# A change to a kernel

A Trainium2 kernel in raw Bass. Each change is traced through the code before it is run; then its result is given, and at the end why.

## The kernel

This version passes the check below. Parts that the changes do not touch are left out, as marked.

~~~python
from contextlib import ExitStack
import numpy as np
import concourse.bass as bass
from concourse import mybir
F32 = mybir.dt.float32
F16 = mybir.dt.float16
I32 = mybir.dt.int32
ACT = mybir.ActivationFunctionType
ALU = mybir.AluOpType
P = 128
H_SCALE = 2.0 ** 8
W_SCALE = 2.0 ** 7
G_SCALE = H_SCALE * W_SCALE
EPS = 1e-5
LO = 32
WARM = 6
GATE_I, GATE_F, GATE_G, GATE_O = range(4)
BANKS = ((GATE_I, GATE_F), (GATE_G, GATE_O))
def build_program(nc, x, src, rel, turned_x, src_by_step, step_columns, src_cols, rel_cols, dst_cols, norm_cols,
                  turned_wih, turned_whh, turned_lin, bih, bhh, bl, rgcn_w, out):
    N, C = x.shape
    E = src.shape[0]
    T = E // N
    NR = rgcn_w.shape[0]
    K = N // P
    G = 4 * C
    HN = N // 2
    UN = 4
    IT = (T - 1) // UN
    SPAN = (T - 1) // 2
    DIRECT = (1, 1 + SPAN)
    DEEP = 5
    RUNS = (SPAN - 1) // DEEP
    SLOTS = DEEP * K
    fetched = [(l, t) for l in range(2) for t in range(1, T) if t not in DIRECT]
    TILES = E // P
    BATCH = 4
    FIRST = BATCH
# ... lines 39 to 42 left out
    NM, NG, NPE = len(order), seen["G"], seen["P"]
    ET = TILES // NM
    PT = ET * NPE + FIRST
    GT = ET * NG
    MS = NM // 2
    GB = NG // 2
    NB = NR * K
    assert C == P and (T - 1) % UN == 0 and RUNS * DEEP == SPAN - 1 and TILES == PT + GT and N == G and MS + FIRST <= 2 * SLOTS
    gate_table = [nc.dram_tensor(f"gate_table{l}", (N, 2 * G), F16, kind="Internal").ap() for l in range(2)]
    msg_table = nc.dram_tensor("msg_table", (N, NR * C), F32, kind="Internal").ap()
    msg_rows = msg_table.rearrange("n (r c) -> (n r) c", c=C)
    code_table = nc.dram_tensor("code_table", (PT, P), F16, kind="Internal").ap()
    with ExitStack() as ctx:
        early = ctx.enter_context(ExitStack())
        def sb_early(name, shape, dt):
            return early.enter_context(nc.sbuf_tensor(name, shape, dt))
        def sb(name, shape, dt):
            return ctx.enter_context(nc.sbuf_tensor(name, shape, dt))
        def sem(name):
            return ctx.enter_context(nc.semaphore(name))
        def pair(name):
            return [sem(f"{name}_{h}") for h in range(2)]
        gates = ctx.enter_context(nc.psum_tensor("gates", [P, 2, 2, 2 * HN], F32))
        work = ctx.enter_context(nc.psum_tensor("work", [P, 4, 512], F32))
        gate_bank = [gates[:, b // 2, b % 2, :] for b in range(4)]
        table_bank = [[gate_bank[2], gate_bank[3], work[:, 2, :], work[:, 3, :]],
                      [work[:, 0, :], work[:, 1, :], work[:, 3, :], gate_bank[2]]]
        sum_bank = [work[:, b, 0:HN] for b in (3, 2)]
        whhT = [sb_early(f"whhT{l}", [P, G], F32) for l in range(2)]
        lin_in = sb_early("lin_in", [P, 4, C], F32)
        src0_in = sb_early("src0_in", [P, N], I32)
        src_direct = sb_early("src_direct", [P, 2, N], I32)
        src_direct16 = sb_early("src_direct16", [P, 2, N], F16)
        bias_in = sb_early("bias_in", [1, 2, 2, G], F32)
        bias_sum = sb_early("bias_sum", [1, 2, G], F32)
        early.close()
        code_onehot = sb("code_onehot", [P, 2, NB, BATCH * P], F16)
        msg_hi = sb("msg_hi", [P, MS + FIRST, C], F16)
        x_nodes = sb("x_nodes", [P, K, C], F32)
        bias_parts = sb("bias_parts", [LO + 1, 2, G], F16)
        bl1_col = sb("bl1_col", [P, 1], F32)
        bl2_row = sb("bl2_row", [1, C], F32)
        rgcn_sb = sb("rgcn_sb", [P, NR, C], F32)
        src_steps = sb("src_steps", [P, T, K], I32)
        src_edges = sb("src_edges", [P, GT], I32)
        rel_edges = sb("rel_edges", [P, GT], I32)
        msg_index = sb("msg_index", [P, GT], I32)
        src_tiles = sb("src_tiles", [PT, P], I32)
        rel_tiles = sb("rel_tiles", [PT, P], I32)
        code_tiles = sb("code_tiles", [PT, P], F16)
        dst_edges = sb("dst_edges", [P, TILES], I32)
        norm_edges = sb("norm_edges", [P, TILES], F32)
        dst_f = sb("dst_f", [P, TILES], F32)
        ident = sb("ident", [P, P], F32)
        ident_scaled = sb("ident_scaled", [P, P], F16)
        ones_row = sb("ones_row", [1, P], F32)
        ones16 = sb("ones16", [LO + 1, P], F16)
        zeros16 = sb("zeros16", [P, 512], F16)
        node_iota_i = sb("node_iota_i", [P, N], I32)
        node_iota = sb("node_iota", [P, N], F16)
        block_iota_i = sb("block_iota_i", [P, NB], I32)
        block_iota = sb("block_iota", [P, NB], F32)
        xT = sb("xT", [P, N], F32)
        wihT = [sb(f"wihT{l}", [P, G], F32) for l in range(2)]
        whh_hi = [sb(f"whh_hi{l}", [P, G], F16) for l in range(2)]
        whh_lo = [sb(f"whh_lo{l}", [P, G], F16) for l in range(2)]
        linT = sb("linT", [P, 4, C], F32)
        src0_row = sb("src0_row", [P, N], F16)
        src_onehot = sb("src_onehot", [P, 3, K, N], F16)
        table_sb = sb("table_sb", [P, K, 2, G], F16)
# ... lines 113 to 120 left out
        h_full = sb("h_full", [P, 2, HN], F32)
        h_hi = sb("h_hi", [P, 2, HN], F16)
        h_lo = sb("h_lo", [P, 2, HN], F16)
        h1T = sb("h1T", [P, N], F32)
        y = sb("y", [P, K, C], F32)
        stats = sb("stats", [P, K, 6], F32)
        mean_var = sb("mean_var", [P, K, 2], F32)
        var_eps = sb("var_eps", [P, K], F32)
        std = sb("std", [P, K], F32)
        rstd = sb("rstd", [P, K], F32)
        x2 = sb("x2", [P, K, C], F32)
        x2T = sb("x2T", [P, N], F32)
        table2_sb = sb("table2_sb", [P, K, NR * C], F32)
        table2_hi = sb("table2_hi", [P, K, NR * C], F16)
        table2_lo = sb("table2_lo", [P, K, NR * C], F16)
        edge_rows = sb("edge_rows", [P, NG, C], F32)
        msg_lo = sb("msg_lo", [P, MS + FIRST, C], F16)
        dst_onehot = [rows[:, s // 2, s % 2, :] for s in range(MS + FIRST)]
        code = sb("code", [P, (PT + BATCH) * P], F16)
        aggT = sb("aggT", [P, N], F32)
        result = sb("result", [P, K, C], F32)
        x_loaded = sem("x_loaded")
# ... lines 143 to 148 left out
        bl_loaded = sem("bl_loaded")
        rgcn_loaded = sem("rgcn_loaded")
        nodes_loaded = sem("nodes_loaded")
# ... lines 152 to 178 left out
        o_ready = pair("o_ready")
# ... lines 180 to 184 left out
        h_lo_ready = pair("h_lo_ready")
        sage_done = sem("sage_done")
        h1T_ready = sem("h1T_ready")
        ln = sem("ln")
        ln_std = sem("ln_std")
        x2_ready = sem("x2_ready")
        x2_turned = sem("x2_turned")
        x2T_ready = sem("x2T_ready")
        msg_projected = sem("msg_projected")
        msg_taken = sem("msg_taken")
        msg_stored = sem("msg_stored")
        table2_hi_ready = sem("table2_hi_ready")
        table2_lo_ready = sem("table2_lo_ready")
        edge_rows_in = [sem(f"edge_rows_in{s}") for s in range(NG)]
# ... lines 199 to 205 left out
        agg_turned = sem("agg_turned")
        result_ready = sem("result_ready")
        result_stored = sem("result_stored")
        def edge_column(i, m):
            by_pe, n = order[m]
            return bass.ds(i * NPE + (FIRST + n) if by_pe else i * NG + (PT + n), 1)
        def unscaled(by_pe, n):
            return gate_bank[n % 4][:, 0:C] if by_pe else edge_rows[:, n, :]
        def steps_done(l, t):
            return l * T + t + 1
        def store_half(engine, h):
            engine.wait_ge(result_ready, 2 * (h + 1))
            engine.dma_start(out[h * HN:(h + 1) * HN, :].rearrange("(k p) c -> p k c", p=P),
                             result[:, 2 * h:2 * (h + 1), :]).then_inc(result_stored, 16)
        block = ctx.enter_context(nc.Block())
        @block.sync
        def _(sp):
            def store_chunk(l, k):
                sp.wait_ge(table_lo, l * K + k + 1)
                sp.dma_start(gate_table[l][k * P:(k + 1) * P, :],
                             table_sb[:, k, :, :].rearrange("p a g -> p (a g)")).then_inc(table_stored, 16)
            sp.dma_start(xT[:, :], turned_x).then_inc(x_loaded, 16)
            sp.dma_start(src0_in[:, :], src_by_step[0, :].partition_broadcast(P)).then_inc(src0_loaded, 16)
            sp.dma_start(bias_in[:, 0, 0, :], bih[0].rearrange("(a g) -> a g", a=1)).then_inc(bias_loaded[0], 16)
            sp.dma_start(src_steps[:, :, :], step_columns).then_inc(src_loaded, 16)
            sp.dma_start(whhT[0][:, :], turned_whh[0]).then_inc(whh_loaded[0], 16)
            sp.dma_start(lin_in[:, :, :], turned_lin).then_inc(lin_loaded, 16)
            for e, t in enumerate(DIRECT):
                sp.dma_start(src_direct[:, e, :], src_by_step[t, :].partition_broadcast(P)
                             ).then_inc(src_direct_loaded, 16)
            sp.dma_start(wihT[1][:, :], turned_wih[1]).then_inc(wih_loaded[1], 16)
            sp.dma_start(whhT[1][:, :], turned_whh[1]).then_inc(whh_loaded[1], 16)
            sp.dma_start(bias_in[:, 1, 0, :], bih[1].rearrange("(a g) -> a g", a=1)).then_inc(bias_loaded[1], 16)
            sp.dma_start(bias_in[:, 1, 1, :], bhh[1].rearrange("(a g) -> a g", a=1)).then_inc(bias_loaded[1], 16)
            sp.dma_start(bl1_col[:, :], bl[0].rearrange("(p a) -> p a", a=1)).then_inc(bl_loaded, 16)
            sp.dma_start(bl2_row[:, :], bl[1].rearrange("(a c) -> a c", a=1)).then_inc(bl_loaded, 16)
            for k in range(K):
                store_chunk(0, k)
            sp.dma_start(rgcn_sb[:, :, :], rgcn_w.rearrange("r i o -> i r o")).then_inc(rgcn_loaded, 16)
            sp.dma_start(x_nodes[:, :, :], x.rearrange("(k p) c -> p k c", p=P)).then_inc(nodes_loaded, 16)
            for buf, a in ((src_tiles, src), (rel_tiles, rel)):
                sp.dma_start(buf[:, :], a[0:PT * P].rearrange("(t p) -> t p", p=P)).then_inc(edges_loaded, 16)
            for buf, a in ((src_edges, src_cols[:, PT:]), (rel_edges, rel_cols[:, PT:]),
                           (dst_edges, dst_cols), (norm_edges, norm_cols)):
                sp.dma_start(buf[:, :], a).then_inc(edges_loaded, 16)
            sp.wait_ge(code_computed, 1)
            sp.dma_start(code_table, code_tiles[:, :]).then_inc(code_stored, 16)
            sp.wait_ge(code_stored, 16)
            sp.wait_ge(h_full_ready[0], T // 2)
            for t in range(0, PT, BATCH):
                sp.dma_start(code[:, t * P:(t + BATCH) * P],
                             code_table[t:t + BATCH, :].rearrange("t p -> (t p)").partition_broadcast(P)
                             ).then_inc(code_loaded, 16)
            for k in range(K):
                store_chunk(1, k)
            for k in range(K):
                sp.wait_ge(msg_taken, k + 1)
                sp.dma_start(msg_table[k * P:(k + 1) * P, :], table2_sb[:, k, :]).then_inc(msg_stored, 16)
            store_half(sp, 0)
            sp.wait_ge(result_stored, 32)
        @block.gpsimd
        def _(pool):
            pool.memset(ident[:, :], 0.0).then_inc(ident_ready, 1)
            pool.wait_ge(ident_ready, 1)
            pool.affine_select(out=ident[:, :], in_=ident[:, :], compare_op=ALU.not_equal, fill=1.0, base=0,
                               pattern=[[-1, P]], channel_multiplier=1).then_inc(ident_ready, 1)
            pool.iota(node_iota_i[:, :], pattern=[[1, N]], base=0, channel_multiplier=0).then_inc(iota_ready, 1)
            pool.iota(block_iota_i[:, :], pattern=[[P, NB]], base=0, channel_multiplier=1).then_inc(iota_ready, 1)
            pool.wait_ge(iota_ready, 2)
            pool.tensor_copy(block_iota[:, :], block_iota_i[:, :]).then_inc(iota_ready, 1)
            pool.wait_ge(src_loaded, 16)
            for turn, (l, t) in enumerate(fetched):
                j = turn % DEEP
                if turn == 0 or fetched[turn - 1][0] != l:
                    pool.wait_ge(table_stored, 16 * K * (l + 1))
                if turn >= DEEP:
                    pool.wait_ge(gates1[1], steps_done(*fetched[turn - DEEP]))
                for k in range(K):
                    pool.indirect_dma_start(
                        rows[:, j * K + k, :, :].rearrange("p a g -> p (a g)"), None, gate_table[l],
                        bass.IndirectOffsetOnAxis(src_steps[:, t, k:k + 1], axis=0)
                        ).then_inc(rows_in[j * K + k], 16)
            pool.wait_ge(edge_ready, 2)
            pool.wait_ge(msg_stored, 16 * K)
            position = [m for m, (by_pe, _) in enumerate(order) if not by_pe]
            for i in range(ET):
                for n in range(NG):
                    if i > 0:
                        pool.wait_ge(msg_lo_ready, (i - 1) * NM + FIRST + position[n] + 1)
                    pool.indirect_dma_start(
                        edge_rows[:, n, :], None, msg_rows,
                        bass.IndirectOffsetOnAxis(msg_index[:, i * NG + n:i * NG + n + 1], axis=0)
                        ).then_inc(edge_rows_in[n], 16)
        @block.scalar
        def _(act):
# ... lines 301 to 303 left out
            def table_parts(l):
                if l == 1:
                    act.wait_ge(table_stored, 16 * K)
                for k in range(K):
                    act.wait_ge(projected, l * K + k + 1)
                    act.activation(table_sb[:, k, 0, :], table_bank[l][k], ACT.Copy).then_inc(table_hi, 1)
            table_parts(0)
            def tanh_of_cell(h, counted):
                act.wait_ge(c_ready[h], counted)
                act.activation(tanh_c[:, h, :], cell[:, h, :], ACT.Tanh).then_inc(tanh_ready[h], 1)
            def high_of_h(h, counted):
                act.wait_ge(h_full_ready[h], counted)
                act.activation(h_hi[:, h, :], h_full[:, h, :], ACT.Copy).then_inc(h_hi_ready[h], 1)
            def gates_i_f(h, counted, scale):
                act.wait_ge(gates0[h], counted)
                act.activation(act_if[:, h, :], gates[:, h, 0, :], ACT.Sigmoid, scale=scale).then_inc(if_ready[h], 1)
            def gate_g(h, counted, scale):
                act.wait_ge(gates1[h], counted)
                act.activation(act_g[:, h, :], gates[:, h, 1, 0:HN], ACT.Tanh, scale=scale).then_inc(g_ready[h], 1)
            def gate_o(h, scale):
                act.activation(act_o[:, h, :], gates[:, h, 1, HN:], ACT.Sigmoid, scale=scale).then_inc(o_ready[h], 1)
            for l in range(2):
                gates_i_f(0, l * T + 1, 1.0)
# ... lines 327 to 330 left out
                if l == 0:
                    act.wait_ge(lin_loaded, 16)
                    for a, scale in enumerate((1 / H_SCALE, 1.0) * 2):
                        act.activation(linT[:, a, :], lin_in[:, a, :], ACT.Copy, scale=scale).then_inc(lin_ready, 1)
                gates_i_f(1, l * T + 1, 1.0)
                gate_g(1, l * T + 1, 1.0)
# ... lines 337 to 350 left out
                        tanh_of_cell(1, now)
                def sage_relu(h):
                    act.wait_ge(sage_done, h + 1)
                    act.activation(h1T[:, h * HN:(h + 1) * HN], work[:, 2, h * HN:(h + 1) * HN], ACT.Relu,
                                   bias=bl1_col[:, :]).then_inc(h1T_ready, 1)
                if l == 0:
                    act.wait_ge(bl_loaded, 32)
                    sage_relu(0)
                    sage_relu(1)
                    table_parts(1)
            act.preload_act_table(ACT.Sqrt)
            def norm_std(which):
                act.wait_ge(ln, which * (2 * K + 4) + 2 * K + 3)
                act.activation(std[:, :], var_eps[:, :], ACT.Sqrt).then_inc(ln_std, 1)
            norm_std(0)
            for k in range(K):
                act.wait_ge(x2_turned, k + 1)
                act.activation(x2T[:, k * P:(k + 1) * P], work[:, k, 0:P], ACT.Copy).then_inc(x2T_ready, 1)
            for k in range(0, K, 2):
                act.wait_ge(msg_projected, k + 1)
                if k >= 2:
                    act.wait_ge(msg_taken, k)
                act.activation(table2_sb[:, k, :], gate_bank[k][:, 0:NR * C], ACT.Copy).then_inc(msg_taken, 1)
            for k in range(K):
                act.wait_ge(msg_taken, k + 1)
                act.activation(table2_hi[:, k, :], table2_sb[:, k, :], ACT.Copy).then_inc(table2_hi_ready, 1)
            def message_hi(slot, column, tile):
                act.activation(msg_hi[:, slot, :], unscaled(*tile), ACT.Copy,
                               scale=norm_edges[:, column]).then_inc(msg_hi_ready, 1)
            for n in range(FIRST):
                act.wait_ge(pe_gathered, n + 1)
# ... lines 382 to 397 left out
        def _(dve):
            def split_whh(l):
                dve.wait_ge(whh_loaded[l], 16)
                dve.tensor_scalar(whh_hi[l][:, :], whhT[l][:, :], W_SCALE, None,
                                  op0=ALU.mult).then_inc(whh_ready, 1)
                dve.wait_ge(whh_ready, 2 * l + 1)
                dve.scalar_tensor_tensor(whh_lo[l][:, :], whhT[l][:, :], W_SCALE, whh_hi[l][:, :],
                                         op0=ALU.mult, op1=ALU.subtract).then_inc(whh_ready, 1)
            def table_parts(l):
                for k in range(K):
                    dve.wait_ge(table_hi, l * K + k + 1)
                    dve.tensor_tensor(table_sb[:, k, 1, :], table_bank[l][k], table_sb[:, k, 0, :],
                                      ALU.subtract).then_inc(table_lo, 1)
            def split_bias(l):
                dve.wait_ge(bias_loaded[l], 32)
                dve.tensor_tensor(bias_sum[:, l, :], bias_in[:, l, 0, :], bias_in[:, l, 1, :],
                                  ALU.add).then_inc(bias_ready, 1)
                dve.wait_ge(bias_zeroed, 1)
                dve.wait_ge(bias_ready, 3 * l + 1)
                dve.tensor_copy(bias_parts[0:1, l, :], bias_sum[:, l, :]).then_inc(bias_ready, 1)
                dve.wait_ge(bias_ready, 3 * l + 2)
                dve.tensor_tensor(bias_parts[LO:LO + 1, l, :], bias_sum[:, l, :], bias_parts[0:1, l, :],
                                  ALU.subtract).then_inc(bias_ready, 1)
            dve.memset(zeros16[:, :], 0.0).then_inc(warm_ready, 1)
            dve.memset(ones16[:, :], 1.0)
            dve.memset(bias_parts[:, :, :], 0.0).then_inc(bias_zeroed, 1)
            dve.memset(ones_row[:, :], 1.0)
            split_bias(0)
            dve.wait_ge(src0_loaded, 16)
            dve.tensor_copy(src0_row[:, :], src0_in[:, :]).then_inc(src0_row_ready, 1)
            dve.wait_ge(iota_ready, 3)
            dve.wait_ge(src0_row_ready, 1)
            for b in range(K):
                dve.tensor_scalar(src_onehot[:, 0, b, :], src0_row[:, :], block_iota[:, b:b + 1], None,
                                  op0=ALU.is_equal).then_inc(src0_ready, 1)
            dve.wait_ge(ident_ready, 2)
            dve.tensor_scalar(ident_scaled[:, :], ident[:, :], G_SCALE, None, op0=ALU.mult).then_inc(ident16_ready, 1)
            table_parts(0)
            def direct_onehot(e):
                for b in range(K):
                    ins = dve.tensor_scalar(src_onehot[:, 1 + e, b, :], src_direct16[:, e, :], block_iota[:, b:b + 1],
                                            G_SCALE, op0=ALU.is_equal, op1=ALU.mult)
                ins.then_inc(direct_ready[e], 1)
# ... lines 441 to 444 left out
            def prepare_edges():
                dve.tensor_copy(node_iota[:, :], node_iota_i[:, :])
                dve.memset(code[:, PT * P:], 0.0)
                dve.wait_ge(edges_loaded, 96)
                dve.scalar_tensor_tensor(code_tiles[:, :], rel_tiles[:, :], float(N), src_tiles[:, :],
                                         op0=ALU.mult, op1=ALU.add).then_inc(code_computed, 1)
                dve.tensor_copy(dst_f[:, :], dst_edges[:, :]).then_inc(edge_ready, 1)
                dve.scalar_tensor_tensor(msg_index[:, :], src_edges[:, :], float(NR), rel_edges[:, :],
                                         op0=ALU.mult, op1=ALU.add).then_inc(edge_ready, 1)
            def build_code(edges, buffer, b):
                dve.tensor_scalar(code_onehot[:, buffer, b, :], code[:, edges], block_iota[:, b:b + 1], None,
                                  op0=ALU.is_equal).then_inc(code_onehot_ready, 1)
            def new_h(h, counted):
                dve.wait_ge(tanh_ready[h], counted)
                dve.scalar_tensor_tensor(h_full[:, h, :], act_o[:, h, :], H_SCALE, tanh_c[:, h, :],
                                         op0=ALU.mult, op1=ALU.mult).then_inc(h_full_ready[h], 1)
            def low_of_h(h, counted):
                dve.wait_ge(h_hi_ready[h], counted)
                dve.tensor_tensor(h_lo[:, h, :], h_full[:, h, :], h_hi[:, h, :], ALU.subtract
                                  ).then_inc(h_lo_ready[h], 1)
            def first_cell(h):
                dve.wait_ge(g_ready[h], l * T + 1)
                dve.tensor_tensor(cell[:, h, :], act_if[:, h, 0:HN], act_g[:, h, :], ALU.mult).then_inc(c_ready[h], 1)
            def build_codes(blocks):
                if l == 1:
                    for b in blocks:
                        build_code(slice(0, BATCH * P), 0, b)
            for l in range(2):
# ... lines 473 to 479 left out
                    split_whh(0)
                    split_bias(1)
                low_of_h(0, l * T + 1)
                build_codes(range(8, NB))
                first_cell(1)
                new_h(1, l * T + 1)
                if l == 0:
                    split_whh(1)
                    prepare_edges()
                    direct_onehot(1)
                def products(h):
                    dve.wait_ge(if_ready[h], now)
                    dve.tensor_tensor(prod_fc[:, h, :], act_if[:, h, HN:], cell[:, h, :], ALU.mult)
                    dve.wait_ge(g_ready[h], now)
                    dve.tensor_tensor(prod_ig[:, h, :], act_if[:, h, 0:HN], act_g[:, h, :], ALU.mult
                                      ).then_inc(ig_ready[h], 1)
                def new_cell(h):
                    dve.wait_ge(ig_ready[h], step)
                    dve.tensor_tensor(cell[:, h, :], prod_ig[:, h, :], prod_fc[:, h, :], ALU.add
                                      ).then_inc(c_ready[h], 1)
# ... lines 500 to 511 left out
                if l == 0:
                    table_parts(1)
            steps = [0]
            def link(ins):
                steps[0] += 1
                ins.then_inc(ln, 1)
            def layer_norm(which, summed, first, residual, dest, ready):
                for h in range(2):
                    chunks = (2 * h, 2 * h + 1)
                    dve.wait_ge(summed, first + h)
                    link(dve.tensor_tensor(y[:, 2 * h:2 * (h + 1), :], sum_bank[h].rearrange("p (k c) -> p k c", k=2),
                                           residual[:, 2 * h:2 * (h + 1), :], ALU.add))
                    dve.wait_ge(ln, steps[0])
                    for k in chunks:
                        link(dve.bn_stats(stats[:, k, :], y[:, k, :]))
                    for k in chunks:
                        dve.wait_ge(ln, steps[0] - 1)
                        link(dve.bn_aggr(mean_var[:, k, :], stats[:, k, :]))
                dve.wait_ge(ln, steps[0])
                link(dve.tensor_scalar(var_eps[:, :], mean_var[:, :, 1], EPS, None, op0=ALU.add))
                dve.wait_ge(ln_std, which + 1)
                link(dve.reciprocal(rstd[:, :], std[:, :]))
                dve.wait_ge(ln, steps[0])
                for k in range(K):
                    dve.tensor_scalar(dest[:, k, :], y[:, k, :], mean_var[:, k, 0:1], rstd[:, k:k + 1],
                                      op0=ALU.subtract, op1=ALU.mult).then_inc(ready, 1)
            dve.wait_ge(nodes_loaded, 16)
            layer_norm(0, sage_done, 3, x_nodes, x2, x2_ready)
            for k in range(1, K, 2):
                dve.wait_ge(msg_projected, k + 1)
                dve.wait_ge(msg_taken, k)
                dve.tensor_copy(table2_sb[:, k, :], gate_bank[k][:, 0:NR * C]).then_inc(msg_taken, 1)
            for k in range(K):
                dve.wait_ge(table2_hi_ready, k + 1)
                dve.tensor_tensor(table2_lo[:, k, :], table2_sb[:, k, :], table2_hi[:, k, :],
                                  ALU.subtract).then_inc(table2_lo_ready, 1)
            def onehot_of_destination(slot, column):
                dve.tensor_scalar(dst_onehot[slot], node_iota[:, :], dst_f[:, column], None,
                                  op0=ALU.is_equal).then_inc(onehot_ready, 1)
            def message_lo(slot, column, tile):
                dve.scalar_tensor_tensor(msg_lo[:, slot, :], unscaled(*tile), norm_edges[:, column],
                                         msg_hi[:, slot, :], op0=ALU.mult, op1=ALU.subtract
                                         ).then_inc(msg_lo_ready, 1)
            for n in range(FIRST):
# ... lines 556 to 566 left out
                    message_lo(m % MS, edge_column(i, m), tile)
                    half, b = m // MS, m % MS
                    if b == 0:
                        dve.wait_ge(pe_gathered, i * NPE + (half + 1) * BATCH)
                    if b < NB:
                        build_code(bass.ds(i * (NPE * P) + (half + 2) * BATCH * P, BATCH * P), half, b)
            layer_norm(1, agg_turned, 1, x2, result, result_ready)
        @block.tensor
        def _(pe):
            def add_bias(l, k, first=False, last=False):
                return pe.matmul(table_bank[l][k], ones16[:, :], bias_parts[:, l, :], start=first, stop=last,
                                 skip_group_check=True)
            def project(l, inT, k, first=False, last=False):
                return pe.matmul(table_bank[l][k], inT[:, k * P:(k + 1) * P], wihT[l][:, :], start=first, stop=last,
                                 skip_group_check=True)
            def keep_warm(bank, n):
                for _ in range(n):
                    pe.matmul(bank, zeros16[:, 0:P], zeros16[:, :], start=True, stop=True)
            pe.wait_ge(warm_ready, 1)
            keep_warm(work[:, 0, :], WARM)
            def step0_gates(l, h, blocks):
                for k in blocks:
                    for b in range(2):
                        for q, gate in enumerate(BANKS[b]):
                            for part in range(2):
                                mm = pe.matmul(gates[:, h, b, q * HN:(q + 1) * HN],
                                               table_sb[:, k, part, gate * P:(gate + 1) * P],
                                               src_onehot[:, 0, k, h * HN:(h + 1) * HN],
                                               start=(k == 0 and q == 0 and part == 0),
                                               stop=(k == K - 1 and q == 1 and part == 1), skip_group_check=True)
                        if k == K - 1:
                            mm.then_inc((gates0, gates1)[b][h], 1)
            pe.wait_ge(x_loaded, 16)
            pe.wait_ge(wih_loaded[0], 16)
            for k in range(K):
                project(0, xT, k, first=True)
                pe.wait_ge(bias_ready, 3)
                add_bias(0, k, last=True).then_inc(projected, 1)
            pe.wait_ge(src0_ready, K)
            for k in range(K):
                pe.wait_ge(table_lo, k + 1)
                step0_gates(0, 0, (k,))
            step0_gates(0, 1, range(K))
            pe.wait_ge(ident16_ready, 1)
            pe.wait_ge(whh_ready, 2)
            pe.wait_ge(lin_ready, 4)
            pe.matmul(work[:, 2, :], linT[:, 1, :], xT[:, :], start=True, stop=False, skip_group_check=True)
            for l in range(2):
                hi, lo = whh_hi[l], whh_lo[l]
                def input_part(h, b):
                    for q, gate in enumerate(BANKS[b]):
                        for k in range(2):
                            for part in range(2):
                                mm = pe.matmul(gates[:, h, b, q * HN + k * P:q * HN + (k + 1) * P],
                                               rows[:, j * K + 2 * h + k, part, gate * P:(gate + 1) * P],
                                               ident_scaled[:, :], start=(q == 0 and k == 0 and part == 0),
                                               stop=False, skip_group_check=True)
                    return mm
                def products(h, b, weights, state, last=False):
                    for q, gate in enumerate(BANKS[b]):
                        for w in weights:
                            mm = pe.matmul(gates[:, h, b, q * HN:(q + 1) * HN], w[:, gate * P:(gate + 1) * P],
                                           state[:, h, :], start=False, stop=last and q == 1,
                                           skip_group_check=True)
                    return mm
                def recurrent(h, split):
                    pe.wait_ge(h_hi_ready[h], split)
                    products(h, 0, (hi, lo), h_hi)
                    pe.wait_ge(h_lo_ready[h], split)
                    products(h, 0, (hi,), h_lo, True).then_inc(gates0[h], 1)
                    products(h, 1, (hi, lo), h_hi)
                    products(h, 1, (hi,), h_lo, True).then_inc(gates1[h], 1)
                def direct_part(e, h, b):
                    for k in range(K):
                        for q, gate in enumerate(BANKS[b]):
                            for part in range(2):
                                pe.matmul(gates[:, h, b, q * HN:(q + 1) * HN],
                                          table_sb[:, k, part, gate * P:(gate + 1) * P],
                                          src_onehot[:, 1 + e, k, h * HN:(h + 1) * HN],
                                          start=(k == 0 and q == 0 and part == 0), stop=False, skip_group_check=True)
                for e, t in enumerate(DIRECT):
                    pe.wait_ge(direct_ready[e], 1)
                    for h in range(2):
                        pe.wait_ge(if_ready[h], l * T + t)
                        direct_part(e, h, 0)
                        pe.wait_ge(o_ready[h], l * T + t)
                        direct_part(e, h, 1)
                    for h in range(2):
                        recurrent(h, l * (T - h) + t)
                    with pe.Fori(0, RUNS) as i:
                        for j in range(DEEP):
                            before = i * DEEP + (l * T + t + j + 1)
                            for h in range(2):
# ... lines 660 to 662 left out
                                input_part(h, 0)
                                pe.wait_ge(o_ready[h], before)
                                input_part(h, 1)
                            for h in range(2):
                                recurrent(h, i * DEEP + (l * (T - h) + t + j + 1))
                def sage_node_major(h):
                    pe.wait_ge(h_full_ready[h], T * (l + 1))
                    for k in range(2):
                        mm = pe.matmul(sum_bank[h][:, k * P:(k + 1) * P], h_full[:, h, k * P:(k + 1) * P],
                                       linT[:, 2, :], start=False, stop=(k == 1), skip_group_check=True)
                    mm.then_inc(sage_done, 1)
                def sage_turned(h):
                    pe.wait_ge(h_full_ready[h], T * (l + 1))
                    pe.matmul(work[:, 2, h * HN:(h + 1) * HN], linT[:, 0, :], h_full[:, h, :], start=False, stop=True,
                              skip_group_check=True).then_inc(sage_done, 1)
                if l == 0:
                    pe.wait_ge(whh_ready, 4)
                    pe.wait_ge(bias_ready, 6)
# ... lines 681 to 684 left out
                    sage_turned(0)
                    pe.wait_ge(o_ready[1], T)
                    add_bias(1, K - 1, first=True)
                    pe.wait_ge(h1T_ready, 1)
                    project(1, h1T, 0, last=True).then_inc(projected, 1)
                    sage_turned(1)
                    project(1, h1T, 1, last=True).then_inc(projected, 1)
                    pe.wait_ge(h1T_ready, 2)
                    project(1, h1T, 2, last=True).then_inc(projected, 1)
                    project(1, h1T, 3, last=True).then_inc(projected, 1)
                    for k in range(K):
                        pe.wait_ge(table_lo, K + k + 1)
                        step0_gates(1, 0, (k,))
                    step0_gates(1, 1, range(K))
                    pe.wait_ge(bl_loaded, 32)
                    for k in range(K):
                        o = sum_bank[k // 2][:, k % 2 * P:(k % 2 + 1) * P]
                        pe.matmul(o, h1T[:, k * P:(k + 1) * P], linT[:, 3, :], start=(k % 2 == 0), stop=False,
                                  skip_group_check=True)
                        pe.matmul(o, ones_row[:, :], bl2_row[:, :], start=False, stop=False,
                                  skip_group_check=True)
                else:
                    keep_warm(work[:, 0, :], WARM)
                    sage_node_major(0)
                    keep_warm(work[:, 0, :], 2)
                    sage_node_major(1)
                    keep_warm(work[:, 0, :], 10)
            for k in range(K):
                pe.wait_ge(x2_ready, k + 1)
                pe.transpose(work[:, k, 0:P], x2[:, k, :], ident[:, :]).then_inc(x2_turned, 1)
            pe.wait_ge(rgcn_loaded, 16)
            for k in range(K):
                pe.wait_ge(x2T_ready, k + 1)
                pe.matmul(gate_bank[k][:, 0:NR * C], x2T[:, k * P:(k + 1) * P],
                          rgcn_sb[:, :, :].rearrange("p r c -> p (r c)"), start=True, stop=True).then_inc(msg_projected, 1)
            pe.sem_inc(msg_free, MS)
            pe.matmul(work[:, 1, :], zeros16[:, 0:P], zeros16[:, :], start=True, stop=False, skip_group_check=True)
            keep_warm(work[:, 0, :], 2 * WARM)
            pe.wait_ge(table2_lo_ready, K)
            def gather(buffer, n):
                for b in range(NB):
                    r, k = divmod(b, K)
                    for part, table in enumerate((table2_hi, table2_lo)):
                        mm = pe.matmul(gate_bank[n % 4][:, 0:C],
                                       code_onehot[:, buffer, b, n % BATCH * P:(n % BATCH + 1) * P],
                                       table[:, k, r * C:(r + 1) * C], start=(b == 0 and part == 0),
                                       stop=(b == NB - 1 and part == 1))
                mm.then_inc(pe_gathered, 1)
            def add_message(slot, hi_count, lo_count):
                pe.wait_ge(onehot_ready, hi_count)
                pe.wait_ge(msg_hi_ready, hi_count)
                pe.matmul(work[:, 1, :], msg_hi[:, slot, :], dst_onehot[slot], start=False, stop=False,
                          skip_group_check=True)
                pe.wait_ge(msg_lo_ready, lo_count)
                pe.matmul(work[:, 1, :], msg_lo[:, slot, :], dst_onehot[slot], start=False, stop=False,
                          skip_group_check=True).then_inc(msg_free, 1)
            pe.wait_ge(code_onehot_ready, NB)
            for n in range(FIRST - 1):
# ... lines 743 to 755 left out
            for h in range(2):
                pe.wait_ge(aggT_ready, h + 1)
                for k in range(2):
                    mm = pe.transpose(sum_bank[h][:, k * P:(k + 1) * P], aggT[:, h * HN + k * P:h * HN + (k + 1) * P],
                                      ident[:, :])
                mm.then_inc(agg_turned, 1)
_LSTM = ["wih", "whh", "bih", "bhh", "wl", "bl", "wr"]
_INS = (["x", "src", "dst", "edge_type_3", "edge_weight"]
# ... lines 764 to 777 left out
def kernel(**inputs):
# ... lines 779 to 782 left out
    for name in _INS:
        a = np.ascontiguousarray(inputs[name])
        arrays[f"in_{name}"] = a
        aps[name] = nc.dram_tensor(f"in_{name}", a.shape, mybir.dt.from_np(a.dtype), kind="ExternalInput").ap()
    out = nc.dram_tensor("out", inputs["x"].shape, F32, kind="ExternalOutput").ap()
    laid = lay_out(arrays)
    for name, a in laid.items():
        arrays[name] = a
        aps[name] = nc.dram_tensor(name, a.shape, mybir.dt.from_np(a.dtype), kind="ExternalInput").ap()
    both = {w: [aps[f"L0_gnn_conv{l}_{w}"] for l in (1, 2)] for w in ("bih", "bhh", "bl")}
# ... lines 793 to 799 left out
~~~

## The check

Each version is built for the chip and then run in the instruction-level simulator with its race detector on. The run must end, and the outputs must be finite and agree with the reference within bounds. A version can fail by a data race, a semaphore race, a deadlock, NaN or inf, wrong values, a read of memory that it has not written, or a refusal by the build. The simulator fills memory that was never written with NaN and refuses most reads of bytes that still belong to an earlier tile.

## Change 1, to the kernel above

~~~diff
--- before.py
+++ after.py
@@ -81,7 +81,8 @@
         x_nodes = sb("x_nodes", [P, K, C], F32)
         bias_parts = sb("bias_parts", [LO + 1, 2, G], F16)
         bl1_col = sb("bl1_col", [P, 1], F32)
-        bl2_row = sb("bl2_row", [1, C], F32)
+        bl2_col = sb("bl2_col", [P, 1], F32)
+        bl2_rows = sb("bl2_rows", [P, C], F32)
         rgcn_sb = sb("rgcn_sb", [P, NR, C], F32)
         src_steps = sb("src_steps", [P, T, K], I32)
         src_edges = sb("src_edges", [P, GT], I32)
@@ -95,7 +96,7 @@
         dst_f = sb("dst_f", [P, TILES], F32)
         ident = sb("ident", [P, P], F32)
         ident_scaled = sb("ident_scaled", [P, P], F16)
-        ones_row = sb("ones_row", [1, P], F32)
+        mean_of_rows = sb("mean_of_rows", [P, P], F32)
         ones16 = sb("ones16", [LO + 1, P], F16)
         zeros16 = sb("zeros16", [P, 512], F16)
         node_iota_i = sb("node_iota_i", [P, N], I32)
@@ -103,6 +104,8 @@
         block_iota_i = sb("block_iota_i", [P, NB], I32)
         block_iota = sb("block_iota", [P, NB], F32)
         xT = sb("xT", [P, N], F32)
+        xT_biased = sb("xT_biased", [P, N], F32)
+        rgcn_centred = sb("rgcn_centred", [P, NR * C], F32)
         wihT = [sb(f"wihT{l}", [P, G], F32) for l in range(2)]
         whh_hi = [sb(f"whh_hi{l}", [P, G], F16) for l in range(2)]
         whh_lo = [sb(f"whh_lo{l}", [P, G], F16) for l in range(2)]
@@ -129,7 +132,7 @@
         std = sb("std", [P, K], F32)
         rstd = sb("rstd", [P, K], F32)
         x2 = sb("x2", [P, K, C], F32)
-        x2T = sb("x2T", [P, N], F32)
+        yT = sb("yT", [P, N], F32)
         table2_sb = sb("table2_sb", [P, K, NR * C], F32)
         table2_hi = sb("table2_hi", [P, K, NR * C], F16)
         table2_lo = sb("table2_lo", [P, K, NR * C], F16)
@@ -188,8 +191,11 @@
         ln = sem("ln")
         ln_std = sem("ln_std")
         x2_ready = sem("x2_ready")
-        x2_turned = sem("x2_turned")
-        x2T_ready = sem("x2T_ready")
+        residual_ready = sem("residual_ready")
+        mean_ready = sem("mean_ready")
+        centred_ready = sem("centred_ready")
+        turned_sum_done = sem("turned_sum_done")
+        yT_ready = sem("yT_ready")
         msg_projected = sem("msg_projected")
         msg_taken = sem("msg_taken")
         msg_stored = sem("msg_stored")
@@ -238,7 +244,8 @@
             sp.dma_start(bias_in[:, 1, 0, :], bih[1].rearrange("(a g) -> a g", a=1)).then_inc(bias_loaded[1], 16)
             sp.dma_start(bias_in[:, 1, 1, :], bhh[1].rearrange("(a g) -> a g", a=1)).then_inc(bias_loaded[1], 16)
             sp.dma_start(bl1_col[:, :], bl[0].rearrange("(p a) -> p a", a=1)).then_inc(bl_loaded, 16)
-            sp.dma_start(bl2_row[:, :], bl[1].rearrange("(a c) -> a c", a=1)).then_inc(bl_loaded, 16)
+            sp.dma_start(bl2_col[:, :], bl[1].rearrange("(p a) -> p a", a=1)).then_inc(bl_loaded, 16)
+            sp.dma_start(bl2_rows[:, :], bl[1].partition_broadcast(P)).then_inc(bl_loaded, 16)
             for k in range(K):
                 store_chunk(0, k)
             sp.dma_start(rgcn_sb[:, :, :], rgcn_w.rearrange("r i o -> i r o")).then_inc(rgcn_loaded, 16)
@@ -354,7 +361,7 @@
                     act.activation(h1T[:, h * HN:(h + 1) * HN], work[:, 2, h * HN:(h + 1) * HN], ACT.Relu,
                                    bias=bl1_col[:, :]).then_inc(h1T_ready, 1)
                 if l == 0:
-                    act.wait_ge(bl_loaded, 32)
+                    act.wait_ge(bl_loaded, 48)
                     sage_relu(0)
                     sage_relu(1)
                     table_parts(1)
@@ -362,15 +369,17 @@
             def norm_std(which):
                 act.wait_ge(ln, which * (2 * K + 4) + 2 * K + 3)
                 act.activation(std[:, :], var_eps[:, :], ACT.Sqrt).then_inc(ln_std, 1)
+            for h in range(2):
+                act.wait_ge(turned_sum_done, h + 1)
+                act.activation(yT[:, h * HN:(h + 1) * HN], work[:, 1, h * HN:(h + 1) * HN], ACT.Copy).then_inc(yT_ready, 1)
             norm_std(0)
-            for k in range(K):
-                act.wait_ge(x2_turned, k + 1)
-                act.activation(x2T[:, k * P:(k + 1) * P], work[:, k, 0:P], ACT.Copy).then_inc(x2T_ready, 1)
+            act.wait_ge(ln, 2 * K + 4)
             for k in range(0, K, 2):
                 act.wait_ge(msg_projected, k + 1)
                 if k >= 2:
                     act.wait_ge(msg_taken, k)
-                act.activation(table2_sb[:, k, :], gate_bank[k][:, 0:NR * C], ACT.Copy).then_inc(msg_taken, 1)
+                act.activation(table2_sb[:, k, :], gate_bank[k][:, 0:NR * C], ACT.Copy, scale=rstd[:, k:k + 1]
+                               ).then_inc(msg_taken, 1)
             for k in range(K):
                 act.wait_ge(msg_taken, k + 1)
                 act.activation(table2_hi[:, k, :], table2_sb[:, k, :], ACT.Copy).then_inc(table2_hi_ready, 1)
@@ -421,7 +430,7 @@
             dve.memset(zeros16[:, :], 0.0).then_inc(warm_ready, 1)
             dve.memset(ones16[:, :], 1.0)
             dve.memset(bias_parts[:, :, :], 0.0).then_inc(bias_zeroed, 1)
-            dve.memset(ones_row[:, :], 1.0)
+            dve.memset(mean_of_rows[:, :], 1.0 / P)
             split_bias(0)
             dve.wait_ge(src0_loaded, 16)
             dve.tensor_copy(src0_row[:, :], src0_in[:, :]).then_inc(src0_row_ready, 1)
@@ -454,6 +463,18 @@
             def build_code(edges, buffer, b):
                 dve.tensor_scalar(code_onehot[:, buffer, b, :], code[:, edges], block_iota[:, b:b + 1], None,
                                   op0=ALU.is_equal).then_inc(code_onehot_ready, 1)
+            def add_bias_to_residual():
+                dve.wait_ge(bl_loaded, 48)
+                dve.wait_ge(x_loaded, 16)
+                dve.wait_ge(nodes_loaded, 16)
+                dve.tensor_scalar(xT_biased[:, :], xT[:, :], bl2_col[:, :], None, op0=ALU.add).then_inc(residual_ready, 1)
+                for k in range(K):
+                    dve.tensor_tensor(x_nodes[:, k, :], x_nodes[:, k, :], bl2_rows[:, :], ALU.add
+                                      ).then_inc(residual_ready, 1)
+            def centre_weights():
+                dve.wait_ge(mean_ready, 1)
+                dve.tensor_tensor(rgcn_centred[:, :], rgcn_sb[:, :, :].rearrange("p r c -> p (r c)"),
+                                  work[:, 0, 0:NR * C], ALU.subtract).then_inc(centred_ready, 1)
             def new_h(h, counted):
                 dve.wait_ge(tanh_ready[h], counted)
                 dve.scalar_tensor_tensor(h_full[:, h, :], act_o[:, h, :], H_SCALE, tanh_c[:, h, :],
@@ -483,6 +504,10 @@
                 build_codes(range(8, NB))
                 first_cell(1)
                 new_h(1, l * T + 1)
+                if l == 0:
+                    add_bias_to_residual()
+                else:
+                    centre_weights()
                 if l == 0:
                     split_whh(1)
                     prepare_edges()
@@ -515,7 +540,7 @@
             def link(ins):
                 steps[0] += 1
                 ins.then_inc(ln, 1)
-            def layer_norm(which, summed, first, residual, dest, ready):
+            def statistics(which, summed, first, residual):
                 for h in range(2):
                     chunks = (2 * h, 2 * h + 1)
                     dve.wait_ge(summed, first + h)
@@ -532,19 +557,22 @@
                 dve.wait_ge(ln_std, which + 1)
                 link(dve.reciprocal(rstd[:, :], std[:, :]))
                 dve.wait_ge(ln, steps[0])
+            def normalise(dest, ready):
                 for k in range(K):
                     dve.tensor_scalar(dest[:, k, :], y[:, k, :], mean_var[:, k, 0:1], rstd[:, k:k + 1],
                                       op0=ALU.subtract, op1=ALU.mult).then_inc(ready, 1)
-            dve.wait_ge(nodes_loaded, 16)
-            layer_norm(0, sage_done, 3, x_nodes, x2, x2_ready)
+            dve.wait_ge(residual_ready, K + 1)
+            statistics(0, sage_done, 3, x_nodes)
             for k in range(1, K, 2):
                 dve.wait_ge(msg_projected, k + 1)
                 dve.wait_ge(msg_taken, k)
-                dve.tensor_copy(table2_sb[:, k, :], gate_bank[k][:, 0:NR * C]).then_inc(msg_taken, 1)
+                dve.tensor_scalar(table2_sb[:, k, :], gate_bank[k][:, 0:NR * C], rstd[:, k:k + 1], None,
+                                  op0=ALU.mult).then_inc(msg_taken, 1)
             for k in range(K):
                 dve.wait_ge(table2_hi_ready, k + 1)
                 dve.tensor_tensor(table2_lo[:, k, :], table2_sb[:, k, :], table2_hi[:, k, :],
                                   ALU.subtract).then_inc(table2_lo_ready, 1)
+            normalise(x2, x2_ready)
             def onehot_of_destination(slot, column):
                 dve.tensor_scalar(dst_onehot[slot], node_iota[:, :], dst_f[:, column], None,
                                   op0=ALU.is_equal).then_inc(onehot_ready, 1)
@@ -570,7 +598,9 @@
                         dve.wait_ge(pe_gathered, i * NPE + (half + 1) * BATCH)
                     if b < NB:
                         build_code(bass.ds(i * (NPE * P) + (half + 2) * BATCH * P, BATCH * P), half, b)
-            layer_norm(1, agg_turned, 1, x2, result, result_ready)
+            dve.wait_ge(x2_ready, K)
+            statistics(1, agg_turned, 1, x2)
+            normalise(result, result_ready)
         @block.tensor
         def _(pe):
             def add_bias(l, k, first=False, last=False):
@@ -671,6 +701,8 @@
                         mm = pe.matmul(sum_bank[h][:, k * P:(k + 1) * P], h_full[:, h, k * P:(k + 1) * P],
                                        linT[:, 2, :], start=False, stop=(k == 1), skip_group_check=True)
                     mm.then_inc(sage_done, 1)
+                    pe.matmul(work[:, 1, h * HN:(h + 1) * HN], linT[:, 2, :], h_full[:, h, :], start=False, stop=(h == 1),
+                              skip_group_check=True).then_inc(turned_sum_done, 1)
                 def sage_turned(h):
                     pe.wait_ge(h_full_ready[h], T * (l + 1))
                     pe.matmul(work[:, 2, h * HN:(h + 1) * HN], linT[:, 0, :], h_full[:, h, :], start=False, stop=True,
@@ -696,27 +728,26 @@
                         pe.wait_ge(table_lo, K + k + 1)
                         step0_gates(1, 0, (k,))
                     step0_gates(1, 1, range(K))
-                    pe.wait_ge(bl_loaded, 32)
                     for k in range(K):
-                        o = sum_bank[k // 2][:, k % 2 * P:(k % 2 + 1) * P]
-                        pe.matmul(o, h1T[:, k * P:(k + 1) * P], linT[:, 3, :], start=(k % 2 == 0), stop=False,
-                                  skip_group_check=True)
-                        pe.matmul(o, ones_row[:, :], bl2_row[:, :], start=False, stop=False,
-                                  skip_group_check=True)
+                        pe.matmul(sum_bank[k // 2][:, k % 2 * P:(k % 2 + 1) * P], h1T[:, k * P:(k + 1) * P], linT[:, 3, :],
+                                  start=(k % 2 == 0), stop=False, skip_group_check=True)
+                    pe.matmul(work[:, 1, :], linT[:, 3, :], h1T[:, :], start=True, stop=False, skip_group_check=True)
+                    pe.wait_ge(residual_ready, 1)
+                    pe.matmul(work[:, 1, :], ident[:, :], xT_biased[:, :], start=False, stop=False, skip_group_check=True)
+                    pe.wait_ge(rgcn_loaded, 16)
+                    pe.matmul(work[:, 0, 0:NR * C], mean_of_rows[:, :], rgcn_sb[:, :, :].rearrange("p r c -> p (r c)"),
+                              start=True, stop=True).then_inc(mean_ready, 1)
                 else:
                     keep_warm(work[:, 0, :], WARM)
                     sage_node_major(0)
                     keep_warm(work[:, 0, :], 2)
                     sage_node_major(1)
                     keep_warm(work[:, 0, :], 10)
+            pe.wait_ge(centred_ready, 1)
             for k in range(K):
-                pe.wait_ge(x2_ready, k + 1)
-                pe.transpose(work[:, k, 0:P], x2[:, k, :], ident[:, :]).then_inc(x2_turned, 1)
-            pe.wait_ge(rgcn_loaded, 16)
-            for k in range(K):
-                pe.wait_ge(x2T_ready, k + 1)
-                pe.matmul(gate_bank[k][:, 0:NR * C], x2T[:, k * P:(k + 1) * P],
-                          rgcn_sb[:, :, :].rearrange("p r c -> p (r c)"), start=True, stop=True).then_inc(msg_projected, 1)
+                pe.wait_ge(yT_ready, k // 2 + 1)
+                pe.matmul(gate_bank[k][:, 0:NR * C], yT[:, k * P:(k + 1) * P], rgcn_centred[:, :], start=True, stop=True
+                          ).then_inc(msg_projected, 1)
             pe.sem_inc(msg_free, MS)
             pe.matmul(work[:, 1, :], zeros16[:, 0:P], zeros16[:, :], start=True, stop=False, skip_group_check=True)
             keep_warm(work[:, 0, :], 2 * WARM)
~~~

### Trace

1. The hunks in order.
- `bl2_row` [1,C] becomes `bl2_col` [P,1] and `bl2_rows` [P,C].
- `ones_row` becomes `mean_of_rows` [P,P].
- New `xT_biased`, `rgcn_centred`; `x2T` renamed `yT`.
- `x2_turned`, `x2T_ready` replaced by `residual_ready`, `mean_ready`, `centred_ready`, `turned_sum_done`, `yT_ready`.
- SP: three DMAs on `bl_loaded`; ACT waits for 48.
- ACT copies `work[:, 1]` halves into `yT`, waits on `ln`, scales `table2_sb` by `rstd`.
- DVE memsets `mean_of_rows` to 1/P.
- DVE `add_bias_to_residual` (layer 0) and `centre_weights` (layer 1, reads `work[:, 0, 0:NR*C]`).
- `layer_norm` split into `statistics` and `normalise`; odd `table2_sb` chunks scaled; `normalise(x2)` moved later.
- PE: transposed sum in `work[:, 1]`, mean matmul in `work[:, 0]`, bias matmul and transposes removed, messages projected from `yT`.

2. Numbers. C = P = 128, N = G = 512, K = 4, HN = 256. Each `work[:, b, :]` is 512 fp32, one bank. `table_bank[1]` is work0, work1, work3, `gate_bank[2]`. `sum_bank` is work3 and work2. T and NR are not printed. Left out and not guessed: ACT's and DVE's step loops, the edge loops, `kernel`, `lay_out`. SBUF grows by about 3 KiB plus 512·NR bytes per partition; the total cannot be formed, since `rows` and others are declared in omitted lines.

3. `bl_loaded`. Three DMAs give 48, and both waiters ask for the full 48. PE's `wait_ge(bl_loaded, 32)` goes together with its only reader, the bias matmul. `partition_broadcast(P)` repeats a source, which a DMA may do. Closed.

4. `residual_ready`. The `tensor_scalar` into `xT_biased` gives 1; four in-place adds on `x_nodes[:, k, :]` give 2 to 5. PE waits for 1 before reading `xT_biased`; DVE waits for K + 1 = 5 before `statistics(0, …)`. Can `dve.wait_ge(nodes_loaded, 16)` hang? SP issues that load after `store_chunk(0, k)`, which needs `table_lo` up to 4 from DVE's `table_parts(0)`, printed before the loop over l. No cycle. `bl2_col` is a [P,1] fp32 pointer scalar, legal on DVE.

5. Bank work1. Its earlier content is layer 1's table chunk 1, read by ACT (`table_hi` 6) and then DVE (`table_lo` 6). PE runs `pe.wait_ge(table_lo, K + k + 1)` up to 8 before the `start=True` matmul into `work[:, 1, :]`, so both readers are done. That matmul writes all 512 columns and sets their bits; the identity matmul and the two half matmuls in `sage_node_major` accumulate. Output is [channel, node]: `linT3ᵀ·h1T + xT + bl2 + linT2ᵀ·h_full`, the transpose of `y`. No other printed matmul starts in that bank in between; `keep_warm` uses work0.

6. ACT's copy out of work1. For h = 0 it runs `act.wait_ge(turned_sum_done, 1)` and reads columns 0:256, all 128 partitions. PE increments that count on the half-0 matmul, then runs `keep_warm(work0, 2)`, then `sage_node_major(1)`: wait `h_full_ready[1]` ≥ 2T, two matmuls into work2, and the matmul into `work[:, 1, 256:512]`. Is that write ordered against ACT's read? It waits on nothing from the copy: `yT_ready` is first awaited by PE at the projection loop, later. `h_full_ready[1]` ≥ 2T follows ACT's last `tanh_of_cell(1, now)`, which is before the copy in ACT's stream, so it says nothing about the copy. In the other direction the copy waits only for count 1. The bytes are disjoint but the bank and quadrants are the same. The Trainium skill, "PSUM — Partial Sum Buffer", states that a TensorE write and a ScalarE read in one bank and quadrant collide even on disjoint columns.

7. Does step 6 single out new code? `sage_relu(0)` reads `work[:, 2, 0:256]` while `sage_turned(1)` writes `work[:, 2, 256:512]`, the same shape. There PE runs `pe.wait_ge(h1T_ready, 1)` before `sage_turned(1)`, which orders the read first. The new pair has no such wait, so step 6 stands as an unordered same-bank pair.

8. Bank work0. The mean matmul overwrites table chunk 0, already released by `table_lo` ≥ 5. It increments `mean_ready` to 1; DVE's `centre_weights` waits for 1 and reads the bank. The next writer is `keep_warm(work[:, 0, :], WARM)` in the `else`, placed before `pe.wait_ge(centred_ready, 1)`. Is it ordered anyway? In layer 1 PE's `recurrent` waits on `h_lo_ready[h]` for steps that DVE issues after `centre_weights`. The printed `low_of_h` increments on its own completion, and many DVE instructions lie between. The chain PE → DVE later step → `centre_weights` covers it, provided the omitted loop keeps that order. Can `mean_ready` hang? PE reaches it after `table_lo` 8, `residual_ready` 1 and `rgcn_loaded`, all produced before DVE's layer-1 `new_h(1, …)`. It closes.

9. `mean_of_rows`. The memset carries no increment. PE reads it after waits on `bias_ready` and `table_lo`, which later DVE instructions increment on completion, behind DVE's own waits. A direct edge is absent; ordering rests on those later increments. This is a lesser suspicion, and it concerns a write many instructions old.

10. `ln` counts. One `statistics` links, per half, 1 + 2 + 2 = 5, so 10, then `var_eps` 11 and `rstd` 12. With K = 4, 2K + 3 = 11 and 2K + 4 = 12, as the constants say. ACT's `wait_ge(ln, 12)` therefore guards its `scale=rstd` read. DVE's own read follows `dve.wait_ge(ln, steps[0])`. The second reciprocal overwrites `rstd` after the edge phase, behind `table2_hi_ready` 4, which ACT gives after its scaled copies.

11. Projection. k = 0, 1 wait `yT_ready` 1 (nodes 0:256); k = 2, 3 wait 2. The zeroing matmul into work1 comes after the wait for 2, so both copies are finished. `msg_taken` alternates 1 (ACT), 2 (DVE), 3, 4 with unchanged waits.

12. Values. `(y − mean)·rstd · W` equals `rstd · y · (W − column mean of W)`, since mean·Σᵢ W[i,o] = Σⱼ y[j]·W̄[o]. The matmul with 1/128 in every cell gives W̄ on each partition. `rstd[:, k]` is per node, and nodes are the partitions of the output. The algebra agrees.

13. `normalise(x2, x2_ready)` reads `y`, `mean_var`, `rstd` before `statistics(1, …)` rewrites them, and `dve.wait_ge(x2_ready, K)` orders both that rewrite and the read of `x2`. The removed transposes took the waits on `x2_ready` and `x2_turned` with them; the gate banks are written after `yT_ready`, hence after layer 1's last gate reads on ACT.

14. Weighing. Counts, values and first writes hold, and no wait cycle appears. One pair is unordered on every schedule: ACT's read of `work[:, 1, 0:256]` after `turned_sum_done` 1 and PE's accumulating matmul into `work[:, 1, 256:512]`. Only two warm-up and two short matmuls separate the increment from that write, so an overlap in time is likely as well. Whether the detector tracks by bank rather than by byte, the Trainium skill does not say; the wait found in step 7 suggests the kernel was built to respect banks. A refusal for SBUF space is possible but cannot be summed. The forecast is a PSUM bank conflict on work1.

Verdict before the run: it fails with a data race (chance of passing: 24 in 100).

### Result

The version failed with a data race.

~~~text
PsumBankConflict: PSUM bank conflict (core 0): PE WRITE(work) and the earlier Activation READ(work) both use PSUM bank 5, partitions 0-31, and nothing orders them: the earlier instruction is Activation instruction #675 and engine PE is only synchronized with Activation instructions through #674.
Prior Instruction I-1514 : ACT Activation wait:S[turned_sum_done]>=1 out=[dt.float32@yT_set:[[512, 128], [1, 256]]] in=[dt.float32@work_set+512:[[2048, 128], [1, 256]], 0, 1, 0] func=ActivationFunctionType.Copy  update:S[yT_ready]++1
Current Instruction I-4881 :  PE Matmult out=[dt.float32@work_set+768:[[2048, 128], [1, 256]]] in=[dt.float32@h_full_set+256:[[512, 128], [1, 256]], dt.float32@linT_set+256:[[512, 128], [1, 128]]] start_tensor_calc=False stop_tensor_calc=True tile_size=(128, 128) tile_position=(0, 0)  update:S[turned_sum_done]++1
~~~

## Trying a fix

Step 6 found this. Bank 5 is `work[:, 1, :]`; I-1514 is the `yT` copy at offset 512, I-4881 the half-1 matmul at 768. PE is synchronized only through Activation #674, while the copy is #675. The half-1 matmul needs a wait for `yT_ready` 1.

~~~diff
--- before.py
+++ after.py
@@ -702,4 +702,6 @@
                                        linT[:, 2, :], start=False, stop=(k == 1), skip_group_check=True)
                     mm.then_inc(sage_done, 1)
+                    if h == 1:
+                        pe.wait_ge(yT_ready, 1)
                     pe.matmul(work[:, 1, h * HN:(h + 1) * HN], linT[:, 2, :], h_full[:, h, :], start=False, stop=(h == 1),
                               skip_group_check=True).then_inc(turned_sum_done, 1)
~~~

The first copy needs only `turned_sum_done` 1, which PE gives before the new wait, so no cycle arises. The second copy follows both half matmuls, and PE already awaits `yT_ready` 2 before zeroing the bank. No count or allocation changes. The remaining risk is a fault hidden behind this one: the ordering of `centre_weights` against `keep_warm`, which rests on a partly printed loop, or the changed values. Both looked sound in the trace. Chance of passing: 87 in 100.

The patched version passed the check.

The pass confirms that `pe.wait_ge(yT_ready, 1)` orders the pair; the patched version was not run on a chip. The patch cures the fault and keeps every part of the change. It gives up the overlap of ScalarE's first `yT` copy with TensorE's half-1 turned matmul and what follows it. Another place to mend is the bank choice: one bank for each half of the turned sum. It needs a bank that is free: `keep_warm` starts groups in `work[:, 0, :]`, and `sum_bank` holds the other two banks of `work`.

## Why change 1 failed

The rule comes from the Trainium skill, "PSUM — Partial Sum Buffer": two engines must be ordered per bank and quadrant, even on disjoint columns. Before the change, each transpose wrote its own bank, `work[:, k, 0:P]`, and ScalarE's copy to `x2T` waited for it. TensorE waited for `x2T_ready` before it next wrote any of these banks, so no later write met that read.

A chip would be harmed when the two overlap: by that page, `PSUM_COLLISION`, status 1004 and mostly wrong data in the read. The overlap on a chip is not run.

The trace in hindsight. Step 6 decided it, naming the reported pair; step 7 supplied the contrast.

Step 2 is false in "about 3 KiB plus 512·NR": `bl2_rows` and `mean_of_rows` take the 512 bytes that `bl2_row` and `ones_row` already reserved per partition, leaving 2048 + 4 = 2052 bytes plus 512·NR.

Step 8's ordering of `keep_warm` after `centre_weights` rested on left-out loops; the patched version keeps those lines and passed, so the check found that order sufficient. Step 9's memset without an increment also stands unchanged in the patched version, which passed. Step 14's likely overlap in time was a guess, not run.

The message settles that the detector tracks banks, and the build accepted the space.

To carry over. When a change lets ScalarE or VectorE read one half of a PSUM accumulation while TensorE still has to write the other half, check whether both halves share a bank and quadrant. If they do, look for an order between the read and the second write. It can be a TensorE wait on the reader's own increment, a chain of waits through another engine that follows the read, or a wait of the reader for the second write.
